# A change to a kernel

A Trainium2 kernel in Tile. Each change is traced through the code before it is run; then its result is given, and at the end why.

## The kernel

This version passes the check below.

~~~python
import heapq
import math
from contextlib import ExitStack
from functools import partial
import concourse.bass as bass
import concourse.tile as tile
from concourse import mybir
from concourse.masks import make_causal_mask, make_identity
from concourse._compat import with_exitstack
F32 = mybir.dt.float32
AF = mybir.ActivationFunctionType
ALU = mybir.AluOpType
AX = mybir.AxisListType
P = 128
HEADS, KV_HEADS, HD = 32, 8, 32
GROUP = HEADS // KV_HEADS
E, R = 8, 16
LORA_SCALE = 2.0
EPS = 1e-5
MASKED = -1e30
QUADS = P // HD
SIGNAL = 0.1
FILL = 0.3
TILING = 0.4
PAIRED = 0.55
SAFE = 0.6
class Task:
    def __init__(self, at=None):
        self.at, self.then = at, []
    def finish(self, at):
        self.at = at
        then, self.then = self.then, []
        for f in then:
            f()
class Slots:
    def __init__(self, n):
        self.free, self.queue = [0.0] * n, []
    def take(self):
        task = Task()
        if self.free and not self.queue:
            task.finish(heapq.heappop(self.free))
        else:
            self.queue.append(task)
        return task
    def give(self, at):
        if self.queue:
            self.queue.pop(0).finish(at)
        else:
            heapq.heappush(self.free, at)
class Op:
    def __init__(self, urgent, **on):
        self.urgent, self.on = urgent, on
        self.ready = self.seq = self.resume = None
class Step:
    def __init__(self, us, issue, needs=(), bank=False, soon=()):
        self.us, self.issue, self.needs = us, issue, list(needs) + list(soon)
        self.tiled = False
        self.bank, self.soon = bank, soon
        self.done = Task()
class Order:
    ENGINES = ("dve", "act", "pool", "sp")
    def __init__(self, banks):
        self.now = self.at = 0.0
        self.free = dict.fromkeys(self.ENGINES, 0.0)
        self.waiting = {e: [] for e in self.ENGINES}
        self.seq = 0
        self.banks = banks
    def start(self, chain, at=0.0):
        task = Task()
        self._go_on(chain, task, at)
        return task
    def _go_on(self, chain, task, at):
        outer, self.at = self.at, at
        self._goes_on(chain, task, at)
        self.at = outer
    def _goes_on(self, chain, task, at):
        what = next(chain, None)
        if what is None:
            task.finish(at)
        elif isinstance(what, Op):
            self.seq += 1
            what.ready, what.seq = at, self.seq
            what.resume = partial(self._go_on, chain, task)
            for e in what.on:
                self.waiting[e].append(what)
        elif isinstance(what, float):
            self._go_on(chain, task, at + what)
        else:
            tasks = [what] if isinstance(what, Task) else what
            left = [t for t in tasks if t.at is None]
            if not left:
                self._go_on(chain, task, max([at] + [t.at for t in tasks]))
                return
            count = [len(left)]
            def one_more():
                count[0] -= 1
                if not count[0]:
                    self._go_on(chain, task, max([at] + [t.at for t in tasks]))
            for t in left:
                t.then.append(one_more)
    def _next(self):
        best = None
        for e in self.ENGINES:
            ops = self.waiting[e]
            if not ops:
                continue
            start = max(self.free[e], min(op.ready for op in ops))
            op = min(
                (op for op in ops if op.ready <= start + 1e-9), key=lambda op: (op.urgent, op.seq)
            )
            us = op.on[e][0]
            sooner = [
                o for o in ops if o.urgent < op.urgent and o.ready < start + us / 2
            ]
            if sooner:
                op = min(sooner, key=lambda o: (o.ready, o.seq))
                start = max(self.free[e], op.ready)
            if best is None or start < best[0]:
                best = (start, e, op)
        return best
    def run(self, until):
        while True:
            what = self._next()
            if what is None or what[0] > until:
                return
            start, e, op = what
            for other in op.on:
                self.waiting[other].remove(op)
            us, issue = op.on[e]
            issue()
            self.free[e] = start + us
            op.resume(start + us + SIGNAL)
    def _ready(self, step):
        at = 0.0
        for t in step.needs:
            if t.at is None:
                return None
            at = max(at, t.at)
        if step.bank:
            if not self.banks.free:
                return None
            at = max(at, self.banks.free[0])
        return at
    def _take(self, step):
        if step.bank:
            heapq.heappop(self.banks.free)
        step.issue()
    def _choice(self, scores, values, lanes):
        later, ready = [], []
        score = scores[0] if scores else None
        pairs = (
            score is not None
            and values
            and values[0].tiled
            and all(t.at is not None for t in score.needs if t not in score.soon)
        )
        for lane in lanes:
            at = self._ready(lane[0])
            if at is None:
                continue
            later.append(at)
            if at <= self.now:
                if lane is values and pairs:
                    ready.append(lane)
                elif at + SAFE <= self.now:
                    return lane, None
                else:
                    ready.insert(0 if not ready or ready[0] is values else len(ready), lane)
        if ready:
            return ready[0], None
        what = self._next()
        if what is not None:
            later.append(max(what[0], self.now + 1e-6))
        if not later:
            raise RuntimeError("TensorE's work cannot go on")
        return None, min(later)
    def tensor(self, scores, urgent, values, dense):
        while True:
            self.run(self.now)
            dense = [lane for lane in dense if lane]
            lanes = [lane for lane in [scores, *urgent, values] if lane]
            lanes += sorted(dense, key=lambda lane: lane[0].bank)
            if not lanes:
                break
            lane, at = self._choice(scores, values, lanes)
            if lane is None:
                self.now = at
                continue
            steps = [lane.pop(0)]
            us = steps[0].us + TILING * steps[0].tiled
            if lane is scores and values and values[0].tiled:
                at = self._ready(values[0])
                if at is not None and at <= self.now:
                    steps.append(values.pop(0))
                    us = steps[0].us + steps[1].us + PAIRED
            for step in steps:
                self._take(step)
            self.now += us
            for step in steps:
                step.done.finish(self.now + FILL)
        self.run(float("inf"))
@with_exitstack
def kernel_body(
    ctx: ExitStack,
    tc: tile.TileContext,
    x: bass.AP,
    w_qkv: bass.AP,
    b_qkv: bass.AP,
    w_o: bass.AP,
    b_o: bass.AP,
    w_gl: bass.AP,
    w_base: bass.AP,
    b_base: bass.AP,
    w_lora: bass.AP,
    rope: bass.AP,
    out: bass.AP,
):
    nc = tc.nc
    NT, D = x.shape
    S = rope.shape[0]
    NQ = S // P
    ND = D // P
    NH = D // 512
    T = NT // P
    QKV = w_qkv.shape[1]
    KVD = KV_HEADS * HD
    NKT = KVD // P
    GL = E + E * R
    PSUM = bass.MemoryType.PSUM
    QSCALE = 1.0 / math.sqrt(HD)
    BANKS, SOFT = 4, 8
    const = ctx.enter_context(tc.tile_pool(name="const", bufs=1))
    xpool = ctx.enter_context(tc.tile_pool(name="xpool", bufs=1))
    acts = ctx.enter_context(tc.tile_pool(name="acts", bufs=3))
    ropes = ctx.enter_context(tc.tile_pool(name="ropes", bufs=1))
    qpool = ctx.enter_context(tc.tile_pool(name="qpool", bufs=3))
    kvpool = ctx.enter_context(tc.tile_pool(name="kvpool", bufs=3))
    soft = ctx.enter_context(tc.tile_pool(name="soft", bufs=SOFT))
    small = ctx.enter_context(tc.tile_pool(name="small", bufs=2))
    ps_sc = ctx.enter_context(tc.tile_pool(name="ps_sc", bufs=1, space=PSUM))
    ps = ctx.enter_context(tc.tile_pool(name="ps", bufs=BANKS, space=PSUM))
    ctx.enter_context(tc.manual_schedule())
    banks = Slots(BANKS)
    soft_slots, act_slots = Slots(SOFT), Slots(3)
    qT_slots, kT_slots, raw_slots, turn_slots = Slots(3), Slots(3), Slots(2), Slots(1)
    xa_slots, y_slots, w_slots = Slots(1), Slots(1), Slots(2)
    order = Order(banks)
    start = order.start
    def dve(us, urgent, issue):
        return Op(urgent, dve=(us, issue))
    def act(us, urgent, issue):
        return Op(urgent, act=(us, issue))
    def pool(us, urgent, issue):
        return Op(urgent, pool=(us, issue))
    def sp(us, issue):
        return Op(0, sp=(us, issue))
    def copy(n, out, in_):
        return Op(
            0,
            act=(0.15 + n * 0.00085, lambda: nc.scalar.copy(out(), in_())),
            dve=(0.15 + n * 0.00105, lambda: nc.vector.tensor_copy(out(), in_())),
        )
    ident = const.tile([P, P], F32, name="ident")
    make_identity(nc, ident)
    cmask = const.tile([P, P], F32, name="cmask")
    make_causal_mask(nc, cmask, MASKED)
    earlier = const.tile([P, E, E], F32, name="earlier")
    nc.gpsimd.memset(earlier, 1.0)
    nc.gpsimd.affine_select(
        out=earlier,
        in_=earlier,
        compare_op=ALU.is_gt,
        fill=0.0,
        base=0,
        pattern=[[1, E], [-1, E]],
        channel_multiplier=0,
    )
    neg_half = const.tile([P, 1], F32, name="neg_half")
    nc.gpsimd.memset(neg_half, -0.5)
    wqkv_sb = const.tile([P, ND, QKV], F32, name="wqkv_sb")
    rope_sb = const.tile([P, NQ, 2, HD], F32, name="rope_sb")
    bqkv_sb = const.tile([P, QKV], F32, name="bqkv_sb")
    wo_sb = const.tile([P, ND, D], F32, name="wo_sb")
    bo_sb = const.tile([P, D], F32, name="bo_sb")
    wgl_sb = const.tile([P, ND, GL], F32, name="wgl_sb")
    wbase_sb = const.tile([P, ND, D], F32, name="wbase_sb")
    wlora_sb = const.tile([P, D], F32, name="wlora_sb")
    bbase_sb = const.tile([P, D], F32, name="bbase_sb")
    LANDS = 2.0
    RATE = 370.0
    loaded = {}
    def load(name, kb, out, in_):
        loaded[name] = Task()
        return name, kb, out, in_
    def chunks(name, w_sb, w, at, n):
        return [
            load(
                (name, at, c),
                P * n * 4 / 1024,
                w_sb[:, c, at : at + n],
                w[c * P : (c + 1) * P, at : at + n],
            )
            for c in range(ND)
        ]
    def loads(what):
        def lands(name):
            yield LANDS
            loaded[name].finish(order.at)
        for name, kb, out, in_ in what:
            yield sp(kb / RATE, lambda: nc.sync.dma_start(out=out, in_=in_))
            start(lands(name), order.at)
    class Norm:
        def __init__(self, name, urgent):
            self.name, self.urgent = name, urgent
            self.stats = None
        def half(self, src, h):
            if self.stats is None:
                self.stats = small.tile([P, NH, 6], F32, tag="stats", name=f"stats_{self.name}")
            cols = slice(h * 512, (h + 1) * 512)
            yield dve(
                0.69,
                self.urgent,
                lambda: nc.vector.bn_stats(out=self.stats[:, h, :], in_=src()[:, cols]),
            )
        def scale(self):
            name = self.name
            def aggr():
                self.mv = small.tile([P, 2], F32, tag="mv", name=f"mv_{name}")
                nc.vector.bn_aggr(out=self.mv, in_=self.stats)
            def eps():
                self.veps = small.tile([P, 1], F32, tag="veps", name=f"veps_{name}")
                nc.vector.tensor_scalar_add(self.veps, self.mv[:, 1:2], EPS)
            def root():
                self.rstd = small.tile([P, 1], F32, tag="rstd", name=f"rstd_{name}")
                nc.gpsimd.tensor_tensor(out=self.rstd, in0=self.veps, in1=neg_half, op=ALU.pow)
            yield dve(0.2, self.urgent, aggr)
            yield dve(0.15, self.urgent, eps)
            yield pool(0.6, 0, root)
        def apply(self, dst, src, h):
            cols = slice(h * 512, (h + 1) * 512)
            yield dve(
                0.7,
                self.urgent,
                lambda: nc.vector.tensor_scalar(
                    dst()[:, cols],
                    src()[:, cols],
                    self.mv[:, 0:1],
                    self.rstd,
                    ALU.subtract,
                    ALU.mult,
                ),
            )
    def add_half(y, z, h, urgent, either=False):
        cols = slice(h * 512, (h + 1) * 512)
        def issue(engine):
            engine.tensor_tensor(out=y()[:, cols], in0=y()[:, cols], in1=z()[:, cols], op=ALU.add)
        on = {"pool": (1.3, partial(issue, nc.gpsimd))}
        if either:
            on["dve"] = (0.7, partial(issue, nc.vector))
        yield Op(urgent, **on)
    def transposes(dst, src, halves, name, slot):
        steps, ready = [], []
        for h in range(NH):
            ready.append(Task())
            def issue(h=h):
                pt = ps.tile([P, 4, P], F32, tag="ps", name=f"pt_{name}_{h}")
                for c in range(4):
                    at = (4 * h + c) * P
                    nc.tensor.transpose(pt[:, c, :], src()[:, at : at + P], ident)
                def end():
                    yield step.done
                    yield copy(512, lambda: dst()[:, 4 * h : 4 * h + 4, :], lambda: pt)
                    banks.give(order.at)
                    ready[h].finish(order.at)
                step = steps_of[h]
                start(end(), order.now)
            steps.append(Step(0.44, issue, [halves[h], slot], bank=True))
        steps_of = list(steps)
        return steps, ready
    def project(lhsT, w_sb, at, n, name, needs, take, more=None):
        acc = []
        steps = []
        def issue(c):
            if not acc:
                acc.append(ps.tile([P, 512], F32, tag="ps", name=f"acc_{name}"))
            last = c == ND - (more is None)
            nc.tensor.matmul(
                acc[0][:, :n],
                lhsT=lhsT()[:, c, :] if c < ND else more[0](),
                rhs=w_sb[:, c, at : at + n] if c < ND else more[1][:, at : at + n],
                start=(c == 0),
                stop=last,
            )
            if last:
                start(take(acc[0], steps_of[c].done), order.now)
        for c in range(ND + (more is not None)):
            us = 0.858 if n == 512 else 0.24
            steps.append(Step(us, partial(issue, c), needs[c], bank=(c == 0)))
        steps_of = list(steps)
        return steps
    def rotated(acc, b_at, n, i, name, urgent, hold):
        nh, half = n // HD, HD // 2
        yield raw_slots.take()
        raw = ropes.tile([P, 512], F32, tag="raw", bufs=2, name=f"raw_{name}")
        yield dve(
            0.1 + n * 0.00115,
            0,
            lambda: nc.vector.tensor_add(raw[:, :n], acc[:, :n], bqkv_sb[:, b_at : b_at + n]),
        )
        banks.give(order.at)
        yield turn_slots.take()
        turn = ropes.tile([P, 512], F32, tag="turn", name=f"turn_{name}")
        raw3, turn3 = (a[:, :n].rearrange("p (h d) -> p h d", d=HD) for a in (raw, turn))
        for a, b in ((0, half), (half, 0)):
            sin = rope_sb[:, i, 1, a : a + half].unsqueeze(1).to_broadcast([P, nh, half])
            yield dve(
                0.1 + n * 0.00065,
                urgent,
                lambda: nc.vector.tensor_tensor(
                    out=turn3[:, :, a : a + half],
                    in0=raw3[:, :, b : b + half],
                    in1=sin,
                    op=ALU.mult,
                ),
            )
        cos = rope_sb[:, i, 0, :].unsqueeze(1).to_broadcast([P, nh, HD])
        yield pool(
            0.2 + n * 0.0021,
            1,
            lambda: nc.gpsimd.tensor_tensor(out=raw3, in0=raw3, in1=cos, op=ALU.mult),
        )
        yield dve(
            0.1 + n * 0.0012,
            urgent,
            lambda: nc.vector.tensor_add(raw[:, :n], raw[:, :n], turn[:, :n]),
        )
        turn_slots.give(order.at)
        hold.append(raw)
    class Sequence:
        def __init__(self, b):
            self.kT = [None] * NKT
            self.kT_taken = [kT_slots.take() for _ in range(NKT)]
            self.has_k, self.v, self.has_v = {}, {}, {}
            self.b = b
            self.left = [NQ * GROUP] * NKT
        def k_tile(self, kt):
            if self.kT[kt] is None:
                self.kT[kt] = kvpool.tile([P, S], F32, tag="kT", name=f"kT_{self.b}_{kt}")
            return self.kT[kt]
    class Tokens:
        def __init__(self, t):
            self.t, self.i = t, t % NQ
            self.qT, self.has_q = {}, [Task() for _ in range(NH)]
            self.has_y, self.h_half = Task(), [Task() for _ in range(NH)]
            self.aT, self.has_aT = None, [Task() for _ in range(ND)]
            self.aT_taken, self.o_done, self.q_done = Task(), Task(), Task()
            self.low_done, self.hT_taken = Task(), Task()
            self.q_left = [GROUP] * NH
            self.seq = None
    class Job:
        def __init__(self, tok, name, has_k=True, has_q=True):
            self.tok, self.name, self.has_k, self.has_q = tok, name, has_k, has_q
            self.issued, self.in_x = Task(), [Task() for _ in range(NH)]
            self.xn = self.xnT = self.after = None
    tokens = [Tokens(t) for t in range(T)]
    first = T - NQ
    line = tokens[:first] + tokens[first + 1 :] + [tokens[first]]
    jobs = [Job(tok, f"{tok.t}", has_q=tok.t != first) for tok in tokens]
    jobs.append(Job(tokens[first], f"{first}q", has_k=False))
    for n, tok in enumerate(line):
        tok.before = line[n - 1] if n else None
        tok.last = n == T - 1
    def load_x(job):
        yield xa_slots.take()
        if job is not jobs[0]:
            yield has_wk
        rows = slice(job.tok.t * P, (job.tok.t + 1) * P)
        job.xn = xpool.tile([P, D], F32, tag="xa", name=f"xa_{job.name}")
        def lands(h):
            yield LANDS
            job.in_x[h].finish(order.at)
        for h in range(NH):
            cols = slice(h * 512, (h + 1) * 512)
            yield sp(
                P * 512 * 4 / 1024 / RATE,
                lambda: nc.sync.dma_start(out=job.xn[:, cols], in_=x[rows, cols]),
            )
            start(lands(h), order.at)
        job.issued.finish(order.at)
    def load_y(tok):
        last = tok.last
        yield (xa_slots if last else y_slots).take()
        yield has_wqkv
        def issue():
            tag = "xa" if last else "y"
            tok.y = xpool.tile([P, D], F32, tag=tag, name=f"y_{tok.t}")
            nc.sync.dma_start(out=tok.y, in_=x[tok.t * P : (tok.t + 1) * P, :])
        yield sp(P * D * 4 / 1024 / RATE, issue)
        yield LANDS
        tok.has_y.finish(order.at)
    def qkv(job, has_k, has_q):
        tok = job.tok
        t, i, seq = tok.t, tok.i, tok.seq
        norm = Norm(f"1_{job.name}", 3)
        halves = [Task() for _ in range(NH)]
        def normed():
            for h in range(NH):
                yield job.in_x[h]
                yield from norm.half(lambda: job.xn, h)
            yield from norm.scale()
            for h in range(NH):
                yield from norm.apply(lambda: job.xn, lambda: job.xn, h)
                halves[h].finish(order.at)
        start(normed())
        def xnT():
            if job.xnT is None:
                job.xnT = acts.tile([P, ND, P], F32, tag="actT", name=f"T_xn_{job.name}")
            return job.xnT
        taken = Task()
        def take_slot():
            if job.after is not None:
                yield job.after.aT_taken
            yield act_slots.take()
            taken.finish(order.at)
        start(take_slot())
        turns, ready = transposes(xnT, lambda: job.xn, halves, f"xn_{job.name}", taken)
        def free_x():
            yield [s.done for s in turns]
            xa_slots.give(order.at)
            if job is jobs[-1]:
                start(load_y(line[-1]), order.at)
        start(free_x())
        def take_kv(acc, done):
            yield done
            if not has_q:
                act_slots.give(order.at)
            has_v = seq.has_v[i]
            def v_issue():
                seq.v[i] = kvpool.tile([P, KVD], F32, tag="v", bufs=6, name=f"v_{t}")
                nc.vector.tensor_add(
                    seq.v[i], acc[:, KVD : 2 * KVD], bqkv_sb[:, D + KVD : D + 2 * KVD]
                )
            yield dve(0.41, 0, v_issue)
            has_v.finish(order.at)
            yield from rotated(acc, D, KVD, i, f"k_{t}", 2, raw_k)
            k_ready.finish(order.at)
        def turn_k():
            pt = ps.tile([P, 4, P], F32, tag="ps", name=f"pt_k_{t}")
            for kt in range(NKT):
                nc.tensor.transpose(pt[:, kt, :], raw_k[0][:, kt * P : (kt + 1) * P], ident)
            def end():
                yield step_k.done
                raw_slots.give(order.at)
                for kt in range(NKT):
                    yield copy(
                        P,
                        lambda: seq.k_tile(kt)[:, i * P : (i + 1) * P],
                        lambda: pt[:, kt, :],
                    )
                banks.give(order.at)
                seq.has_k[i].finish(order.at)
            start(end(), order.now)
        raw_k, k_ready = [], Task()
        step_k = Step(0.23, turn_k, [k_ready] + seq.kT_taken, bank=True)
        raw_q, q_ready = [[] for _ in range(NH)], [Task() for _ in range(NH)]
        def take_q(h, acc, done):
            yield done
            if h == NH - 1:
                act_slots.give(order.at)
            yield from rotated(acc, h * 512, 512, i, f"q_{t}_{h}", 2, raw_q[h])
            yield qT_slots.take()
            q_ready[h].finish(order.at)
        def turn_q(h):
            pt = ps.tile([P, 4, P], F32, tag="ps", name=f"pt_q_{t}_{h}")
            for c in range(4):
                nc.tensor.transpose(pt[:, c, :], raw_q[h][0][:, c * P : (c + 1) * P], ident)
            def end():
                yield steps_q[h].done
                raw_slots.give(order.at)
                tok.qT[h] = qpool.tile([P, 4, P], F32, tag="qT", name=f"qT_{t}_{h}")
                yield act(
                    0.6, 0, lambda: nc.scalar.activation(tok.qT[h], pt, AF.Copy, scale=QSCALE)
                )
                banks.give(order.at)
                tok.has_q[h].finish(order.at)
            start(end(), order.now)
        steps_q = [Step(0.44, partial(turn_q, h), [q_ready[h]], bank=True) for h in range(NH)]
        def needs(at, n):
            return [
                [ready[c // 4]] + ([loaded["qkv", at, c]] if not t else []) for c in range(ND)
            ]
        def take_aT():
            yield tok.has_q
            yield act_slots.take()
            tok.aT_taken.finish(order.at)
        products, turned = [], []
        if has_k:
            products += project(
                xnT, wqkv_sb, D, 2 * KVD, f"kv_{t}", needs(D, 2 * KVD), take_kv
            )
            turned.append(step_k)
        if has_q:
            for h in range(NH):
                products += project(
                    xnT,
                    wqkv_sb,
                    h * 512,
                    512,
                    f"q_{t}_{h}",
                    needs(h * 512, 512),
                    partial(take_q, h),
                )
            turned += steps_q
            start(take_aT())
        return turns, products, turned
    def attention_out(tok):
        t = tok.t
        norms = Norm(f"2_{t}", 2), Norm(f"3_{t}", 2)
        halves = [Task() for _ in range(NH)]
        summed = [Task() for _ in range(NH)]
        slot = Task()
        def w():
            if not hasattr(tok, "w"):
                tok.w = xpool.tile([P, D], F32, tag="wide", bufs=2, name=f"w_{t}")
            return tok.w
        def take_slot():
            if tok.before is not None:
                yield tok.before.o_done
            yield w_slots.take()
            slot.finish(order.at)
        start(take_slot())
        def take(h, acc, done):
            yield done
            if h == NH - 1:
                act_slots.give(order.at)
                tok.o_done.finish(order.at)
            cols = slice(h * 512, (h + 1) * 512)
            yield dve(0.69, 0, lambda: nc.vector.tensor_add(w()[:, cols], acc, bo_sb[:, cols]))
            banks.give(order.at)
            yield from norms[0].half(w, h)
            halves[h].finish(order.at)
        def sum_half(h):
            yield from norms[0].apply(w, w, h)
            yield from add_half(lambda: tok.y, w, h, 1, tok.last)
            yield from norms[1].half(lambda: tok.y, h)
            summed[h].finish(order.at)
        def rest():
            yield halves
            yield tok.has_y
            yield from norms[0].scale()
            for h in range(NH):
                start(sum_half(h), order.at)
            yield summed
            yield from norms[1].scale()
            for h in range(NH):
                yield from norms[1].apply(w, lambda: tok.y, h)
                tok.h_half[h].finish(order.at)
        start(rest())
        first = [loaded["o", 0, c] for c in range(ND)]
        steps = []
        for h in range(NH):
            needs = [
                ([tok.has_aT[ND - 2], slot] if not c else [tok.has_aT[c]])
                + ([first[c]] if not t else [])
                for c in range(ND)
            ]
            steps += project(
                lambda: tok.aT, wo_sb, h * 512, 512, f"o_{t}_{h}", needs, partial(take, h)
            )
        return steps
    def gate(t, logits_ps, w):
        lg = small.tile([P, E], F32, tag="lg", name=f"lg_{t}")
        yield dve(0.16, 2, lambda: nc.vector.tensor_copy(lg, logits_ps))
        nmax = small.tile([P, 1], F32, tag="gmax", name=f"gmax_{t}")
        yield dve(0.16, 2, lambda: nc.vector.tensor_reduce(nmax, lg, AX.X, ALU.max, negate=True))
        own = lg.unsqueeze(2).to_broadcast([P, E, E])
        other = lg.unsqueeze(1).to_broadcast([P, E, E])
        ex = small.tile([P, E], F32, tag="ex", name=f"ex_{t}")
        def exps():
            yield act(0.3, 1, lambda: nc.scalar.activation(ex, lg, AF.Exp, bias=nmax))
        has_ex = start(exps(), order.at)
        above = small.tile([P, E, E], F32, tag="above", bufs=1, name=f"above_{t}")
        tied = small.tile([P, E, E], F32, tag="tied", bufs=1, name=f"tied_{t}")
        rank = small.tile([P, E], F32, tag="rank", name=f"rank_{t}")
        for us, issue in (
            (0.3, lambda: nc.vector.tensor_tensor(out=above, in0=other, in1=own, op=ALU.is_gt)),
            (0.3, lambda: nc.vector.tensor_tensor(out=tied, in0=other, in1=own, op=ALU.is_equal)),
            (0.3, lambda: nc.vector.tensor_tensor(out=tied, in0=tied, in1=earlier, op=ALU.mult)),
            (0.3, lambda: nc.vector.tensor_tensor(out=above, in0=above, in1=tied, op=ALU.add)),
            (0.22, lambda: nc.vector.tensor_reduce(rank, above, AX.X, ALU.add)),
        ):
            yield dve(us, 2, issue)
        yield has_ex
        total = small.tile([P, 1], F32, tag="gtot", name=f"gtot_{t}")
        yield dve(
            0.25,
            2,
            lambda: nc.vector.scalar_tensor_tensor(
                w, rank, 2.0, ex, ALU.is_lt, ALU.mult, accum_out=total
            ),
        )
        yield dve(0.16, 2, lambda: nc.vector.reciprocal(total, total))
        yield dve(
            0.23,
            2,
            lambda: nc.vector.tensor_scalar(w, w, total, LORA_SCALE, ALU.mult, ALU.mult),
        )
    def ffn(tok):
        t = tok.t
        def hT():
            if not hasattr(tok, "hT"):
                tok.hT = acts.tile([P, ND, P], F32, tag="actT", name=f"T_h_{t}")
            return tok.hT
        taken = Task()
        def take_slot():
            yield tok.h_half[0]
            yield act_slots.take()
            taken.finish(order.at)
            tok.hT_taken.finish(order.at)
        start(take_slot())
        turns, ready = transposes(hT, lambda: tok.w, tok.h_half, f"h_{t}", taken)
        low_in = Task()
        def take_gl(gl, done):
            yield done
            w = small.tile([P, E], F32, tag="w", name=f"w_{t}")
            yield from gate(t, gl[:, :E], w)
            tok.low = small.tile([P, E, R], F32, tag="low", bufs=1, name=f"low_{t}")
            yield dve(
                0.29,
                2,
                lambda: nc.vector.tensor_tensor(
                    out=tok.low,
                    in0=gl[:, E:GL].rearrange("p (e r) -> p e r", r=R),
                    in1=w.unsqueeze(2).to_broadcast([P, E, R]),
                    op=ALU.mult,
                ),
            )
            banks.give(order.at)
            low_in.finish(order.at)
        def turn_low():
            pt = ps.tile([P, 4, P], F32, tag="ps", name=f"pt_low_{t}")
            nc.tensor.transpose(pt[:, 0, :], tok.low.rearrange("p e r -> p (e r)"), ident)
            def end():
                yield step_low.done
                tok.lowT = small.tile([P, P], F32, tag="lowT", bufs=1, name=f"lowT_{t}")
                yield copy(P, lambda: tok.lowT, lambda: pt[:, 0, :])
                banks.give(order.at)
                tok.low_done.finish(order.at)
            start(end(), order.now)
        step_low = Step(0.11, turn_low, [low_in], bank=True)
        norm = Norm(f"4_{t}", 3)
        halves = [Task() for _ in range(NH)]
        added, out_halves = [Task() for _ in range(NH)], [Task() for _ in range(NH)]
        def take(n, acc, done):
            yield done
            cols = slice(n * 512, (n + 1) * 512)
            yield dve(
                0.69, 0, lambda: nc.vector.tensor_add(tok.w[:, cols], acc, bbase_sb[:, cols])
            )
            banks.give(order.at)
            yield from norm.half(lambda: tok.w, n)
            halves[n].finish(order.at)
        def out_half(h):
            yield from norm.apply(lambda: tok.w, lambda: tok.w, h)
            yield from add_half(lambda: tok.y, lambda: tok.w, h, 2, tok.last)
            added[h].finish(order.at)
            cols = slice(h * 512, (h + 1) * 512)
            yield sp(
                0.7,
                lambda: nc.sync.dma_start(
                    out=out[t * P : (t + 1) * P, cols], in_=tok.y[:, cols]
                ),
            )
            yield LANDS
            out_halves[h].finish(order.at)
        def rest():
            yield halves
            act_slots.give(order.at)
            yield from norm.scale()
            for h in range(NH):
                start(out_half(h), order.at)
            yield added
            w_slots.give(order.at)
            yield out_halves
            if not tok.last:
                y_slots.give(order.at)
        start(rest())
        def needs(name, at, more=()):
            return [
                [ready[c // 4]] + ([loaded[name, at, c]] if not t else []) for c in range(ND)
            ] + list(more)
        gl = project(
            hT,
            wgl_sb,
            0,
            GL,
            f"gl_{t}",
            [[r, loaded["gl"]] if not t else [r] for r in (ready[c // 4] for c in range(ND))],
            take_gl,
        )
        f = [
            project(
                hT,
                wbase_sb,
                n * 512,
                512,
                f"f_{t}_{n}",
                needs("base", 0, [[tok.low_done] + ([loaded["lora"]] if not t else [])]),
                partial(take, n),
                more=(lambda: tok.lowT, wlora_sb),
            )
            for n in range(NH)
        ]
        return turns, gl + f[0][:ND] + f[1][:2] + f[0][ND:] + f[1][2:], [step_low]
    class Group:
        def __init__(self, tok, at, n):
            self.tok, self.seq, self.at, self.n = tok, tok.seq, at, n
            self.kt = at // GROUP
            self.name = f"{tok.t}_{at}"
            self.parts = 2 if self.tok in line[-2:] else 1
            self.exps, self.normed = [Task() for _ in range(QUADS)], [Task() for _ in range(QUADS)]
            self.pr, self.prT = [None] * QUADS, [None] * QUADS
            self.has_prT = [Task() for _ in range(QUADS)]
    def scores(g):
        tok, seq = g.tok, g.seq
        i, n = tok.i, (tok.i + 1) * P
        sc = ps_sc.tile([P, QUADS, 512], F32, tag="sc", name=f"sc_{g.name}")
        for c in range(g.n):
            for r in range(QUADS):
                rows = slice(r * HD, (r + 1) * HD)
                nc.tensor.matmul(
                    sc[:, r, c * n : (c + 1) * n],
                    lhsT=tok.qT[g.kt][rows, (g.at + c) % GROUP, :],
                    rhs=seq.kT[g.kt][rows, :n],
                    start=True,
                    stop=True,
                )
        sc4 = sc[:, :, : g.n * n].rearrange("p r (c k) -> p r c k", c=g.n)
        nmax = small.tile([P, QUADS, GROUP], F32, tag="nmax", name=f"nmax_{g.name}")
        total = small.tile([P, QUADS, GROUP], F32, tag="total", name=f"total_{g.name}")
        rtot = small.tile([P, QUADS, GROUP], F32, tag="rtot", name=f"rtot_{g.name}")
        def quadrant(r):
            yield soft_slots.take()
            pr = soft.tile([P, GROUP, P], F32, tag="soft", name=f"pr_{g.name}_{r}")
            pr = g.pr[r] = pr.rearrange("p a b -> p (a b)")
            for c in range(g.n):
                yield act(
                    0.42 + n * 0.00092,
                    1,
                    lambda: nc.scalar.activation(
                        pr[:, c * n : (c + 1) * n],
                        sc4[:, r, c, :],
                        AF.Exp,
                        bias=nmax[:, r, c : c + 1],
                        accum_out=total[:, r, c : c + 1],
                    ),
                )
            g.exps[r].finish(order.at)
            yield dve(0.17, 1, lambda: nc.vector.reciprocal(rtot[:, r, : g.n], total[:, r, : g.n]))
            for c in range(g.n):
                yield pool(
                    0.3 + n * 0.00085,
                    1,
                    lambda: nc.gpsimd.tensor_scalar(
                        pr[:, c * n : (c + 1) * n],
                        pr[:, c * n : (c + 1) * n],
                        rtot[:, r, c : c + 1],
                        1.0,
                        ALU.mult,
                        ALU.mult,
                    ),
                )
            g.normed[r].finish(order.at)
        def softmax():
            yield g.scored.done
            tok.q_left[g.kt] -= g.n
            if not tok.q_left[g.kt]:
                qT_slots.give(order.at)
            seq.left[g.kt] -= g.n
            if not seq.left[g.kt]:
                kT_slots.give(order.at)
            q = QUADS // g.parts
            for r0 in range(0, QUADS, q):
                some = slice(r0, r0 + q)
                diag = sc4[:, some, :, i * P : n]
                yield dve(
                    0.15 + q * g.n * 0.135,
                    1,
                    lambda: nc.vector.tensor_tensor(
                        out=diag,
                        in0=diag,
                        in1=cmask.unsqueeze(1).unsqueeze(1).to_broadcast([P, q, g.n, P]),
                        op=ALU.add,
                    ),
                )
                yield dve(
                    0.15 + q * g.n * n * 0.00105,
                    1,
                    lambda: nc.vector.tensor_reduce(
                        nmax[:, some, : g.n], sc4[:, some], AX.X, ALU.max, negate=True
                    ),
                )
                for r in range(r0, r0 + q):
                    start(quadrant(r), order.at)
        start(softmax(), order.now)
    def turn(g, r):
        m = g.n * (g.tok.i + 1)
        pt = ps.tile([P, 4, P], F32, tag="ps", name=f"pt_p_{g.name}_{r}")
        for j in range(m):
            nc.tensor.transpose(pt[:, j, :], g.pr[r][:, j * P : (j + 1) * P], ident)
        def end():
            yield g.turned[r].done
            soft_slots.give(order.at)
            yield soft_slots.take()
            prT = g.prT[r] = soft.tile([P, NQ, P], F32, tag="soft", name=f"prT_{g.name}_{r}")
            yield copy(m * P, lambda: prT[:, :m, :], lambda: pt[:, :m, :])
            banks.give(order.at)
            g.has_prT[r].finish(order.at)
        start(end(), order.now)
    def values(g):
        tok, i = g.tok, g.tok.i
        if tok.aT is None:
            tok.aT = acts.tile([P, ND, P], F32, tag="actT", name=f"aT_{tok.t}")
        av = ps.tile([P, GROUP, P], F32, tag="ps", name=f"av_{g.name}")
        for c in range(g.n):
            for j in range(i + 1):
                for r in range(QUADS):
                    head = g.kt * GROUP + r
                    nc.tensor.matmul(
                        av[r * HD : (r + 1) * HD, c, :],
                        lhsT=g.seq.v[j][:, head * HD : (head + 1) * HD],
                        rhs=g.prT[r][:, c * (i + 1) + j, :],
                        start=(j == 0),
                        stop=(j == i),
                    )
        def end():
            yield g.valued.done
            for r in range(QUADS):
                soft_slots.give(order.at)
            yield copy(
                g.n * P, lambda: tok.aT[:, g.at : g.at + g.n, :], lambda: av[:, : g.n, :]
            )
            banks.give(order.at)
            for c in range(g.n):
                tok.has_aT[g.at + c].finish(order.at)
        start(end(), order.now)
    has_wk, has_wqkv = Task(), Task()
    def all_loads():
        q = chunks("qkv", wqkv_sb, w_qkv, 0, D)
        rotate = [
            load("rope", 128, rope_sb, rope.rearrange("(i p) a d -> p i a d", p=P)),
            load("bqkv", 768, bqkv_sb, b_qkv.broadcast_to([P, QKV])),
        ]
        early = chunks("qkv", wqkv_sb, w_qkv, D, 2 * KVD) + q[:2] + rotate + q[2:4]
        then = q[4:]
        for c in range(ND):
            loaded["qkv", 512, c] = loaded["qkv", 0, c]
        late = (
            chunks("o", wo_sb, w_o, 0, D)
            + [
                load("bo", 512, bo_sb, b_o.broadcast_to([P, D])),
                load("gl", 544, wgl_sb, w_gl.rearrange("(c p) e -> p c e", p=P)),
            ]
            + chunks("base", wbase_sb, w_base, 0, D)
            + [
                load("lora", 512, wlora_sb, w_lora),
                load("bbase", 512, bbase_sb, b_base.broadcast_to([P, D])),
            ]
        )
        def chain():
            yield jobs[0].issued
            yield from loads(early)
            has_wk.finish(order.at)
            yield jobs[1].issued
            yield from loads(then)
            has_wqkv.finish(order.at)
            yield from loads(late)
        start(chain())
    all_loads()
    sequences = [Sequence(b) for b in range(T // NQ)]
    for tok in tokens:
        tok.seq = sequences[tok.t // NQ]
        tok.seq.has_k[tok.i], tok.seq.has_v[tok.i] = Task(), Task()
    for n, job in enumerate(jobs):
        at = line.index(job.tok) if job.has_q else n
        job.after = line[at - 1] if at > 2 else line[0] if at == 2 else None
        start(load_x(job))
    for tok in line[:-1]:
        start(load_y(tok))
    score_lane, value_lane, turn_lanes, dense_lanes = [], [], [], []
    groups = []
    for tok in line:
        n = min(GROUP, NQ // (tok.i + 1))
        groups += [Group(tok, at, n) for at in range(0, ND, n)]
    *groups, g0, g1 = groups
    groups.insert(len(groups) - 1, g1)
    groups.insert(len(groups) - 3, g0)
    for k, g in enumerate(groups):
        tok = g.tok
        blocks = g.n * (tok.i + 1)
        needs = [tok.has_q[g.kt]] + [tok.seq.has_k[i] for i in range(tok.i + 1)]
        soon = groups[k - 1].exps if k else []
        if k > 1:
            needs += [s.done for s in groups[k - 2].turned]
        g.scored = Step(0.218 * blocks, partial(scores, g), needs, soon=soon)
        g.turned = [
            Step(0.109 * blocks, partial(turn, g, r), [g.normed[r]], bank=True)
            for r in range(QUADS)
        ]
        needs = g.has_prT + [tok.seq.has_v[i] for i in range(tok.i + 1)] + [tok.aT_taken]
        g.valued = Step(0.218 * blocks, partial(values, g), needs, bank=True)
        g.scored.tiled = g.valued.tiled = True
        score_lane.append(g.scored)
        value_lane += g.turned + [g.valued]
    left = list(jobs)
    for n in range(T + 2):
        if n > 1:
            dense_lanes.append(attention_out(line[n - 2]))
        while n < T and left and (left[0].tok.t <= line[n].t or n == T - 1):
            job = left.pop(0)
            turns, dense, turns_after = qkv(job, job.has_k, job.has_q)
            turn_lanes += [turns, turns_after]
            dense_lanes.append(dense)
        if n > 1:
            turns, dense, turn_low = ffn(line[n - 2])
            turn_lanes += [turns, turn_low]
            dense_lanes.append(dense)
    order.tensor(score_lane, turn_lanes, value_lane, dense_lanes)
def _arrays(inputs):
    import numpy as np
    a = {k: np.asarray(v) for k, v in inputs.items()}
    x = a["L0_attn_x"]
    b, s, d = x.shape
    half = HD // 2
    paired = np.concatenate([np.arange(half) * 2, np.arange(half) * 2 + 1])
    per = P // HD
    heads = np.array(
        [
            (kt * per + r) * GROUP + j
            for kt in range(KV_HEADS // per)
            for j in range(GROUP)
            for r in range(per)
        ]
    )
    q_cols = (heads[:, None] * HD + paired[None, :]).ravel()
    k_cols = d + (np.arange(KV_HEADS)[:, None] * HD + paired[None, :]).ravel()
    v_cols = d + KV_HEADS * HD + np.arange(KV_HEADS * HD)
    order = np.concatenate([q_cols, k_cols, v_cols])
    o_rows = (heads[:, None] * HD + np.arange(HD)[None, :]).ravel()
    one = np.float32(1.0)
    freq = one / np.float32(10000.0) ** (np.arange(0, HD, 2, dtype=np.float32) / np.float32(HD))
    angle = np.arange(s, dtype=np.float32)[:, None] * freq[None, :].astype(np.float32)
    cos, sin = np.cos(angle), np.sin(angle)
    rope = np.stack(
        [np.concatenate([cos, cos], 1), np.concatenate([-sin, sin], 1)], axis=1
    ).astype(np.float32)
    e, r, _ = a["L0_ffn_lora_A"].shape
    lora_a = a["L0_ffn_lora_A"].reshape(e * r, d)
    laid = {
        "x": x.reshape(b * s, d),
        "w_qkv": a["L0_attn_w_qkv"].T[:, order],
        "b_qkv": a["L0_attn_b_qkv"][order][None, :],
        "w_o": a["L0_attn_w_o"].T[o_rows, :],
        "b_o": a["L0_attn_b_o"][None, :],
        "w_gl": np.concatenate([a["L0_ffn_gate_w"], lora_a], axis=0).T,
        "w_base": a["L0_ffn_base_w"].T,
        "b_base": a["L0_ffn_base_b"][None, :],
        "w_lora": a["L0_ffn_lora_B"].transpose(0, 2, 1).reshape(e * r, d),
        "rope": rope,
    }
    return {k: np.ascontiguousarray(v) for k, v in laid.items()}, (b, s, d)
def kernel(**inputs):
    import concourse.bacc as _bacc
    import concourse.tile as _tile
    from concourse.bass_utils import run_bass_kernel_spmd as _run
    laid, shape = _arrays(inputs)
    nc = _bacc.Bacc("TRN2", target_bir_lowering=False, num_devices=1)
    arrays, args = {}, []
    for name, a in laid.items():
        arrays[f"in_{name}_dram"] = a
        args.append(
            nc.dram_tensor(
                f"in_{name}_dram", a.shape, mybir.dt.from_np(a.dtype), kind="ExternalInput"
            ).ap()
        )
    args.append(
        nc.dram_tensor(
            "out_0_dram", (shape[0] * shape[1], shape[2]), F32, kind="ExternalOutput"
        ).ap()
    )
    with _tile.TileContext(nc) as tc:
        kernel_body(tc, *args)
    r = _run(nc, [arrays], core_ids=[0])
    return r.results[0]["out_0_dram"].reshape(shape)
~~~

## The check

Each version is built for the chip and then run in the instruction-level simulator with its race detector on. The run must end, and the outputs must be finite and agree with the reference within bounds. A version can fail by a data race, a semaphore race, a deadlock, NaN or inf, wrong values, a read of memory that it has not written, or a refusal by the build. The simulator fills memory that was never written with NaN and refuses most reads of bytes that still belong to an earlier tile. Tile gives a tile its slot at its first write; tiles of one tag take their slots in the order in which the code first writes them, while other ready work may be reordered; a deadlock over slots is found when the kernel is built.

## Change 1, to the kernel above

~~~diff
--- before.py
+++ after.py
@@ -145,29 +145,35 @@
         if step.bank:
             heapq.heappop(self.banks.free)
         step.issue()
+    def _is_ready(self, step):
+        at = self._ready(step)
+        return at is not None and at <= self.now
+    def _comes(self, step):
+        return all(t.at is not None for t in step.needs if t not in step.soon)
     def _choice(self, scores, values, lanes):
-        later, ready = [], []
+        later, ready, last = [], [], []
         score = scores[0] if scores else None
-        pairs = (
-            score is not None
-            and values
-            and values[0].tiled
-            and all(t.at is not None for t in score.needs if t not in score.soon)
-        )
+        value = values[0] if values and values[0].tiled else None
+        waiting = []
+        if score is not None and value is not None:
+            if self._comes(score):
+                waiting.append(values)
+            if self._comes(value) and not self._is_ready(value):
+                waiting.append(scores)
         for lane in lanes:
             at = self._ready(lane[0])
             if at is None:
                 continue
             later.append(at)
             if at <= self.now:
-                if lane is values and pairs:
-                    ready.append(lane)
+                if any(lane is w for w in waiting):
+                    last.append(lane)
                 elif at + SAFE <= self.now:
                     return lane, None
                 else:
-                    ready.insert(0 if not ready or ready[0] is values else len(ready), lane)
-        if ready:
-            return ready[0], None
+                    ready.append(lane)
+        if ready or last:
+            return (ready + last)[0], None
         what = self._next()
         if what is not None:
             later.append(max(what[0], self.now + 1e-6))
@@ -188,11 +194,9 @@
                 continue
             steps = [lane.pop(0)]
             us = steps[0].us + TILING * steps[0].tiled
-            if lane is scores and values and values[0].tiled:
-                at = self._ready(values[0])
-                if at is not None and at <= self.now:
-                    steps.append(values.pop(0))
-                    us = steps[0].us + steps[1].us + PAIRED
+            if lane is scores and values and values[0].tiled and self._is_ready(values[0]):
+                steps.append(values.pop(0))
+                us = steps[0].us + steps[1].us + PAIRED
             for step in steps:
                 self._take(step)
             self.now += us
@@ -993,7 +997,7 @@
         n = min(GROUP, NQ // (tok.i + 1))
         groups += [Group(tok, at, n) for at in range(0, ND, n)]
     *groups, g0, g1 = groups
-    groups.insert(len(groups) - 1, g1)
+    groups.insert(len(groups) - 0, g1)
     groups.insert(len(groups) - 3, g0)
     for k, g in enumerate(groups):
         tok = g.tok
@@ -1007,8 +1011,8 @@
             Step(0.109 * blocks, partial(turn, g, r), [g.normed[r]], bank=True)
             for r in range(QUADS)
         ]
-        needs = g.has_prT + [tok.seq.has_v[i] for i in range(tok.i + 1)] + [tok.aT_taken]
-        g.valued = Step(0.218 * blocks, partial(values, g), needs, bank=True)
+        needs = [tok.seq.has_v[i] for i in range(tok.i + 1)] + [tok.aT_taken]
+        g.valued = Step(0.218 * blocks, partial(values, g), needs, bank=True, soon=g.has_prT)
         g.scored.tiled = g.valued.tiled = True
         score_lane.append(g.scored)
         value_lane += g.turned + [g.valued]
~~~

### Trace

1. The diff, hunk by hunk.
- Hunk 1: adds `_is_ready` and `_comes`; `_choice` builds `waiting` and `last` in place of `pairs`. It alters the order in which TensorE steps are issued, and so the first-write order of tags "ps", "soft" and "actT".
- Hunk 2: the pairing test in `tensor` calls `_is_ready(values[0])`.
- Hunk 3: `g1` is inserted at `len(groups) - 0`; this moves `g1`.
- Hunk 4: `g.has_prT` moves from `needs` to `soon=` of `g.valued`.
No shape, engine, pool size or operand changes. No semaphore is written by hand.

2. Hunk 4. Does `values(g)` lose its wait on the transposed probabilities? `Step.__init__` sets `self.needs = ... list(needs) + list(soon)`, and `_ready` loops over `step.needs`. The four `has_prT` tasks stay in that list, so `g.prT[r]` is written by `copy(m * P, ...)` before `values` is issued. Only `_comes` skips them. The dependency is kept.

3. Hunk 2. The old code took `at = self._ready(values[0])` and tested `at is not None and at <= self.now`. `_is_ready` is those same lines. The bank pop in `_take` still follows a check of `self.banks.free`, and the score step has no bank. The behaviour is identical.

4. Hunk 1. Can a step be returned unready, or never? Every lane in `ready` or `last` passed `at <= self.now`. A lane in `last` is still returned by `(ready + last)[0]` when nothing else is ready, so the scores lane is lowered in priority but never held. Can both lanes be in `waiting`? Yes, when the score comes and the value comes but is not ready; then values is not in `last` and scores is taken alone. If the value is ready, only `values` waits, and the scores lane pairs with it in `tensor`. No livelock in the Python loop follows.

5. Hunk 3, by hand. The input shape is not printed; `sc` holds 512 columns per quadrant, `prT` is `[P, NQ, P]` under the tag of `[P, GROUP, P]`, which fits NQ = 4; D = 32 × 32 = 1024, ND = 8. Groups per token: i=0 has n=4, 2 groups (at 0, 4); i=1 has n=2, 4 groups; i=2 and i=3 have n=1, 8 groups. `line[-1]` is `tokens[first]` (call it Z, i=0) with g0, g1; `line[-2]` is token T-1 (call it Y, i=3) with a0..a7.
- Old: after the first insert a0..a6, g1, a7; the second goes before the last three (a6, g1, a7): a0..a5, g0, a6, g1, a7.
- New: after the first insert a0..a7, g1; the second goes before (a6, a7, g1): a0..a5, g0, a6, a7, g1.
So only a7 and g1 swap.

6. The "sc" tile, `bufs=1`, four banks. `soon = groups[k - 1].exps` and `groups[k - 2].turned` are indexed by the new list, so a7 waits on a6's exps and g0's turns, and g1 waits on a7's exps and a6's turns. The exps are the last readers of `sc`; the next `sc` is written after they are issued. The chain is rebuilt for the new order.

7. Tags "nmax", "total", "rtot", `bufs=2`. Group k writes a slot that group k-2 held. The last readers of `rtot` of k-2 are the GpSimd scalings before `g.normed[r]`, which precede `turned`, and group k needs `groups[k - 2].turned`. Both slots are free in issue order for a7 and g1.

8. Tag "qT", three slots. Y holds qT[0] until a3 and qT[1] until its last kt=1 group; Z needs qT[0] for g0 and qT[1] for g1. At g0, Y's qT[1] and Z's qT[0] are live: two. Z's qT[1] makes three, or takes the slot Y's qT[0] gave back at a3. g1 now comes later, so Z's qT[1] is read later and Y's qT[1] is freed one group earlier. The count is at most 3 against `Slots(3)`.

9. Tag "kT". `left = [NQ * GROUP]` = 16 per kt; Y gives 4 × 1 and Z gives 1 × 4 for each kt, whichever comes first. No later sequence waits for these slots.

10. Tag "actT", three slots: is there a cycle at the tail? Y's aT is taken after `tok.has_q`; Z's xnT waits on `job.after.aT_taken` (Y), is given back in `take_q` at h=1, and Z's aT is then taken. In the value lane g0.valued needs Z's `aT_taken` and stands before a6.turned in both orders. Y's aT now completes at a7, before g1.valued. Y's output projection can then finish, gives its aT slot at `h == NH - 1`, and Y's hT takes a slot after `h_half[0]`: live are Z's aT, Y's hT and at most the hT of `line[-3]`, whose FFN depends on neither a7 nor g1. Z's `take_slot` waits on `tok.before.o_done`, which is Y's, now earlier. The dependencies run forward only.

11. Does the model's slot order match the tiles' first writes? A slot may be taken in `act_slots` before the tile is first written: aT is first written by the copy in `values.end`, after `aT_taken`. Tile assigns at first write. Each tile's first write is issued after a model take, and each give follows the issue of the last reader, so at any point in issue order the written, unreleased tiles number at most the slots taken, at most 3. The same count holds for "soft" (8), "wide" (2) and "ps" (4: popped in `_take`, given after the evacuating copy). A schedule run in issue order therefore always finds a slot.

12. Can the model itself stall with "TensorE's work cannot go on"? "soft": group k's four pr tiles become four prT tiles by give-then-take in `turn.end`. The queue is FIFO, so a prT take can queue behind pr takes of group k+1. Group k+1 asks for 4; k holds 4; group k-1 has turned before k+1 is scored, holding up to 4 prT until valued. Case: k-1 holds 4 prT, k holds 4 pr, k+1 queues 4. k-1's valued is ahead in the lane and holds no soft need; it gives 4 to k+1. k's turns then give and take at once, and k+2 cannot be scored until all of k's turns are done. k+2's takes could queue before k's last prT take only if issued sooner; the take follows `turned.done` immediately, while k+2's follow its score, mask and max. The count closes, and delaying scores only lowers demand.

13. Banks in the model. A projection holds a bank across steps; `gl` holds one until `low`, a LoRA step needs `turn_low`, which needs a bank: gl is released first, f0 and f1 hold two, leaving two shared with other lanes. Whether the new timing fills all four with waiting projections cannot be settled without running the clock; other lanes' projections wait on transposes that need banks only at c=4 (`ready[1]`), and o-projections on `has_aT[7]` after starting at `has_aT[6]`. Now a7 follows a6 directly, which shortens Y's hold. For Z, chunks 4–7 arrive together. The risk is small and lessened at the tail.

14. PSUM accumulation. Each `av` group runs j=0..i with `start=(j == 0)` inside one `values` call, before the next c starts. The Trainium skill, "PSUM — Partial Sum Buffer", states that such a first matmul clears written-bits in its own bank and quadrants only; pairing puts scores in other banks and does not interleave inside the call. Sums are unaffected by order.

15. Weighing. Every data dependency stays in `step.needs`, the slot counts bound the live tiles, and the arithmetic is unchanged. The riskiest new access is `values` reading `g.prT[r]` with `has_prT` under `soon`, closed by `list(needs) + list(soon)`. The remaining risk is a bank stall under the new timing, possible but not shown. The version is expected to pass.

Verdict before the run: it passes the check (chance of passing: 85 in 100).

### Result

The version deadlocked.

~~~text
DeadlockException: Deadlock detected!
Tile stats_2_5_3694 (needed by I-3708, InstBNStats from kernel.py::327) is waiting for a slot of tag 'stats' of pool 'small' (bufs=2); all of that tag's slots are held by stats_1_8_3623, stats_3_4_3687.
Tile pt_p_6_1_3_3768 (needed by I-3769, InstMatmult from kernel.py::914) is waiting for a slot of tag 'ps' of pool 'ps' (bufs=4); all of that tag's slots are held by acc_o_5_1_3689, pt_p_6_1_0_3741, pt_p_6_1_1_3747, pt_p_6_1_2_3756.
If the tiles on a line above must be live at the same time, raise bufs= for their tag or give some of them another tag.
  line 1095, in kernel: with _tile.TileContext(nc) as tc:
~~~

## Trying a fix

First line: `stats_2_5` finds both "stats" slots held by `stats_1_8` and `stats_3_4`. `Norm.half` writes the tile and only `aggr` frees it, yet no `Slots` counts it. `xa_slots` admits one open norm of a job, `w_slots` two tokens, each with one open norm at a time: three against `bufs=2`. The new `_choice`, likely through `waiting.append(scores)`, shifts the issue order until all three overlap. The second line likely follows: the add that empties `acc_o_5_1` and perhaps the copies of `pt_p_6_1_0` to `_2` stand behind the stuck `InstBNStats` on VectorE. The repair here supplies three slots. "mv", "veps" and "rstd" have the same bound, through `apply`, and get three too; a wait in the model would hold back projections.

~~~diff
--- before.py
+++ after.py
@@ -320,5 +320,5 @@
         def half(self, src, h):
             if self.stats is None:
-                self.stats = small.tile([P, NH, 6], F32, tag="stats", name=f"stats_{self.name}")
+                self.stats = small.tile([P, NH, 6], F32, tag="stats", bufs=3, name=f"stats_{self.name}")
             cols = slice(h * 512, (h + 1) * 512)
             yield dve(
@@ -330,11 +330,11 @@
             name = self.name
             def aggr():
-                self.mv = small.tile([P, 2], F32, tag="mv", name=f"mv_{name}")
+                self.mv = small.tile([P, 2], F32, tag="mv", bufs=3, name=f"mv_{name}")
                 nc.vector.bn_aggr(out=self.mv, in_=self.stats)
             def eps():
-                self.veps = small.tile([P, 1], F32, tag="veps", name=f"veps_{name}")
+                self.veps = small.tile([P, 1], F32, tag="veps", bufs=3, name=f"veps_{name}")
                 nc.vector.tensor_scalar_add(self.veps, self.mv[:, 1:2], EPS)
             def root():
-                self.rstd = small.tile([P, 1], F32, tag="rstd", name=f"rstd_{name}")
+                self.rstd = small.tile([P, 1], F32, tag="rstd", bufs=3, name=f"rstd_{name}")
                 nc.gpsimd.tensor_tensor(out=self.rstd, in0=self.veps, in1=neg_half, op=ALU.pow)
             yield dve(0.2, self.urgent, aggr)
~~~

Three slots equal one job norm plus two token norms, so no first write can find its tag full, whatever the order. The cost is 64 + 3 × 32 = 160 bytes per partition; the pools then total about 212,224 of roughly 212,992 bytes, which is tight. A second uncounted tag could still show, such as "low", "lowT" or "above" for the last two tokens, but the single "y" slot separates all others. Chance of passing: 87 in 100.

The patched version passed the check.

The run confirms that three slots for these four tags let the build finish and the check pass; the patched version was not run on a chip. It cures the fault for the check and adds no wait, and it keeps the whole change for 160 bytes more per partition. The extra slots for "mv", "veps" and "rstd" rest on the count and were not tested alone. A `Slots(2)` for the "stats" tiles in the model would be another place to mend; it was not run.

## Why change 1 failed

The deciding rule is the count of live tiles against `bufs`, and it comes from the code and the message. `tc.manual_schedule()` keeps each engine's instructions in the order in which the kernel wrote them, so a `bn_aggr` that would free a slot cannot pass a blocked `bn_stats`. Before the change only timing kept a third norm from opening. With NQ = 4 the `g1` swap comes after group 6_1 and likely plays no part.

On a chip. The build stops while the instructions are being ordered, so no program exists and nothing reaches a chip.

The trace in hindsight. No step visited `Norm`. Step 1 listed the tags whose order moves and left out "stats". Step 11 counted only tags that have a `Slots` object and then concluded "A schedule run in issue order therefore always finds a slot". It assumed that every shared tag was counted by the model, and step 15 repeated this as "the slot counts bound the live tiles".

Listing the `tag=` names against the `Slots(...)` lines shows "stats" uncounted at `bufs=2`, used by `Norm(f"1_{job.name}", 3)`, the pair in `attention_out` and `Norm(f"4_{t}", 3)`. The exact collision needs the clock run, but the open risk was printed, and 85 in 100 left too little room for it.

Step 13's bank stall is not the fault. A stall in the model would raise "TensorE's work cannot go on", not this message, and the patched version keeps `BANKS` at 4. Steps 5 to 10 went mostly to the tail swap.

To carry over. When a change retimes a kernel that issues instructions from its own scheduler, list every pool tag that the scheduler does not count, and compare the most tiles that independent chains can hold live with the tag's `bufs`.
